# A change to a kernel

A Trainium2 kernel in raw Bass. Each change is traced through the code before it is run; then its result is given, and at the end why.

## The inputs

From the reference program:

~~~python
kernel_name = 'mk_metaformer_d2_conv_nhwc256_r4_c0e1d2'
~~~

The reference program's inputs, by name, type and shape:

~~~text
x: float32 [32, 16, 16, 64]
L0_conv_w1: float32 [3, 3, 64, 64]
L0_conv_b1: float32 [64]
L0_conv_w2: float32 [3, 3, 64, 64]
L0_conv_b2: float32 [64]
L0_ffn_router_w: float32 [8, 64]
L0_ffn_w1: float32 [8, 64, 64]
L0_ffn_b1: float32 [8, 64]
L0_ffn_w2: float32 [8, 64, 64]
L0_ffn_b2: float32 [8, 64]
L1_conv_Wd: float32 [8, 64, 64]
L1_conv_Wc: float32 [64, 512]
L1_conv_bc: float32 [64]
L1_ffn_Wr: float32 [64, 8]
L1_ffn_br: float32 [8]
L1_ffn_W1: float32 [8, 64, 64]
L1_ffn_b1: float32 [8, 64]
L1_ffn_g1: float32 [8, 64]
L1_ffn_be1: float32 [8, 64]
L1_ffn_m1: float32 [8, 64]
L1_ffn_v1: float32 [8, 64]
L1_ffn_W2: float32 [8, 64, 64]
L1_ffn_b2: float32 [8, 64]
L1_ffn_g2: float32 [8, 64]
L1_ffn_be2: float32 [8, 64]
L1_ffn_m2: float32 [8, 64]
L1_ffn_v2: float32 [8, 64]
L1_ffn_Wo: float32 [8, 64, 64]
L1_ffn_bo: float32 [8, 64]
~~~

## The kernel

This version passes the check below. Parts that the changes do not touch are left out, as marked.

~~~python
from contextlib import ExitStack
import concourse.bass as bass
from concourse import mybir
ALU = mybir.AluOpType
ACT = mybir.ActivationFunctionType
AX = mybir.AxisListType
F32 = mybir.dt.float32
F32R = mybir.dt.float32r
P = 128
B, H, W, C = 32, 16, 16, 64
E = 8
T = 4
# ... lines 13 to 15 left out
NB = NP // 2
T2 = 2 * T
NG = 4
GP = NP // NG
# ... lines 20 to 33 left out
def wait(eng, sem, value):
    if isinstance(value, int) and value <= 0:
        return
    eng.wait_ge(sem, value)
def rep(ap, axis, n):
    shape = list(ap.shape)
    shape[axis] = n
    return ap.broadcast_to(shape)
def metaformer_kernel(nc, a, out):
    ctx = ExitStack()
    with ctx:
        def sb(name, shape, dt=F32):
            return ctx.enter_context(nc.sbuf_tensor(name, shape, dt))
# ... lines 47 to 67 left out
        rank = sb("rank", [P, T2 * E])
        neg_half = sb("neg_half", [P, 16])
        pos_half = sb("pos_half", [P, 16])
        eps_vec = sb("eps_vec", [P, 2 * T2])
# ... lines 72 to 78 left out
        b2m = sb("b2m", [T2 * E, T2, C])
# ... lines 80 to 109 left out
        root = sb("root", [P, NP])
        Ac = sb("Ac", [P, NP, C])
        YZ = sb("YZ", [P, NP, 2, C])
        Zd = sb("Zd", [P, NP, P])
        Td = sb("Td", [P, NP, P])
        u_sum = sb("u_sum", [P, NP])
        u_own = sb("u_own", [P, NP, 2])
        z_own = sb("z_own", [P, NP, 2])
        yv = sb("yv", [C, 4, NP, 2])
        g1 = sb("g1", [C, NP * 2])
        g2 = sb("g2", [C, NP, 2])
        gsig = sb("gsig", [P, NP])
        gspread = sb("gspread", [P, NP, C])
        xc = sb("xc", [P, T2, C])
        xnb = sb("xnb", [P, 2, T2, C])
        xs = sb("xs", [P, 3, CH])
        scaled = sb("scaled", [P, 2, 2, 2, 2 * P])
        yTs = sb("yTs", [P, CH])
        yTf = sb("yTf", [P, 2, 2 * P])
        one1 = sb("one1", [P, T2 * E])
        m12 = sb("m12", [P, 6, T2])
        tmp, raw1, one2, diff = (bank[7][:, T2 * E * n:T2 * E * (n + 1)] for n in range(4, 8))
        both = sb("both", [P, T2 * E])
        cw = sb("cw", [P, T2 * E])
        cT = sb("cT", [T2 * E, 2, P])
        c_dram = nc.dram_tensor("c_dram", [NB, 2, E, CH], F32)
# ... lines 136 to 143 stand in the diff
        ln_sq = [Td_flat[:, 4 * P + T2 * (C + 1) * st:4 * P + T2 * (C + 1) * (st + 1)].rearrange("p (t c) -> p t c", c=C + 1)
                 for st in range(2)]
        fsum = sb("fsum", [P, T2, C])
        feat = Td_flat[:, 13 * P:15 * P].rearrange("p (j n) -> p j n", n=C)
        featT = Td[0:C, 0:4, :].rearrange("p i n -> p (i n)")
        fl = sb("fl", [P, 4, T, E])
        fm = sb("fm", [P, 4, T])
        whl = sb("whl", [P, T, 2, E], F32R)
        wT = sb("wT", [2 * E, T * P], F32R)
        wspread = YZ[:, :, :, :].rearrange("p (k i) t c -> p k (i t c)", k=KP).rearrange("p k (u t n) -> p k u t n", u=2, t=T)
        b2sel = sb("b2sel", [P, KP, 2, E])
        u16 = sb("u16", [2 * E, C])
        ctab = sb("ctab", [P, T * C])
        S = sem
        x_in = [S(f"x_in{g}") for g in range(NG)]
        x_first = [S(f"x_first{half}") for half in range(2)]
        w_gate, w_moe, w_conv, w_ffn, w_vec = S("w_gate"), S("w_moe"), S("w_conv"), S("w_ffn"), S("w_vec")
        consts, consts_v, zeroed = S("consts"), S("consts_v"), S("zeroed")
        vecs_ready, cols_ready = S("vecs_ready"), S("cols_ready")
        neg_shift_dup = S("neg_shift_dup")
        w_hi, router_ready, f2_scaled, b2_sel, diag_zero = (S(n) for n in ("w_hi", "router_ready", "f2_scaled", "b2_sel", "diag_zero"))
        own_zero = S("own_zero")
        bn_step, bn_pow, s2_spread = S("bn_step"), S("bn_pow"), S("s2_spread")
        conv_wT, conv_wTs, conv_v, conv_vs = S("conv_wT"), S("conv_wTs"), S("conv_v"), S("conv_vs")
        tok_stats_taken = S("tok_stats_taken")
        tok_mean_var = S("tok_mean_var")
# ... lines 170 to 213 left out
        moe_var_eps = S("moe_var_eps")
        moe_rstd_ready = S("moe_rstd_ready")
        moe_centred = S("moe_centred")
        moe_normed = S("moe_normed")
        moe_residual = S("moe_residual")
        tok_T = S("tok_T")
        tok_T_copied = S("tok_T_copied")
        logits_done = S("logits_done")
        route_step = S("route_step")
        route_tanh = S("route_tanh")
        c_T = S("c_T")
        bias_in = S("bias_in")
        c_copied = S("c_copied")
        c_written = S("c_written")
        c_spread = [S(f"c_spread{k}") for k in range(KP)]
        hidden_done = S("hidden_done")
        hidden_gelu = S("hidden_gelu")
        hidden_scaled = S("hidden_scaled")
        second_done = S("second_done")
        moe_y_copied = S("moe_y_copied")
        moe_y_back = S("moe_y_back")
        moe_added = S("moe_added")
        ln_summed = [S(f"ln_summed{st}") for st in range(2)]
        ln_centred = [S(f"ln_centred{st}") for st in range(2)]
        ln_squared = [S(f"ln_squared{st}") for st in range(2)]
        ln_var_ready = [S(f"ln_var_ready{st}") for st in range(2)]
# ... lines 240 to 245 stand in the diff
        conv_copied = S("conv_copied")
        mix_back_done = S("mix_back_done")
        mix_added = S("mix_added")
        ffn_T = S("ffn_T")
        ffn_T_copied = S("ffn_T_copied")
        batch_sum = S("batch_sum")
        rt_tensor = S("rt_tensor")
        rt_logits = S("rt_logits")
        rt_vector = S("rt_vector")
        rt_scalar = S("rt_scalar")
        rt_exp_table = S("rt_exp_table")
        rt_spread = S("rt_spread")
        rt_copied_vector = S("rt_copied_vector")
        rt_copied_scalar = S("rt_copied_scalar")
        const_added = S("const_added")
        layer1_done = S("layer1_done")
        layer1_relu = S("layer1_relu")
        layer2_done = S("layer2_done")
        layer2_scaled = S("layer2_scaled")
        layer3_done = S("layer3_done")
        ffn_y_copied = S("ffn_y_copied")
        ffn_y_back = S("ffn_y_back")
        ffn_added = S("ffn_added")
        stored = S("stored")
        x_dram = a["x"].rearrange("b h w c -> (b h w c)").rearrange("(i p n) -> p i n", p=P, n=T * C)
        o_dram = out.rearrange("b h w c -> (b h w c)").rearrange("(i p n) -> p i n", p=P, n=T * C)
        def blk(t, b):
            return t[:, bass.ds(2 * b, 2), :].rearrange("p i (t c) -> p (i t) c", c=C)
        STEPS = 2 * ROUNDS
        def ns_group(n):
            return 2 * (n // STEPS) + n % 2
        def ns_last(n):
            return n % STEPS >= STEPS - 2
        def z_moves(n):
            return sum(not ns_last(m) for m in range(n))
        GRAM_BANK, Y0_BANK = (0, 1, 6, 6), (2, 3, 6, 6)
        HP = NP // 2
        COL_ZU, COL_W, COL_C1, COL_C2 = 0, 2 * NP, 4 * NP, 6 * NP
        COL_VECS = 8 * NP
        def halves(j):
# ... lines 286 to 291 stand in the diff
            for half in range(2):
                first = slice(GP // 2 * half, GP // 2 * (half + 1))
                sp.dma_start(x[:, first, :], x_dram[:, first, :]).then_inc(x_first[half], 16)
            for g in range(1, NG):
                sp.dma_start(x[:, GP * g:GP * (g + 1), :], x_dram[:, GP * g:GP * (g + 1), :]).then_inc(x_in[g], 16)
            sp.dma_start(gw1[:, :], a["L0_conv_w1"][1, 1]).then_inc(w_gate, 16)
            sp.dma_start(gw2[:, :], a["L0_conv_w2"][1, 1]).then_inc(w_gate, 16)
            sp.wait_ge(zeroed, 2)
            for name in VECS:
                sp.dma_start(vec_rows[ROW[name]:ROW[name] + KP, :],
                             a[name].rearrange("(k two) h -> k (two h)", two=2)).then_inc(w_vec, 16)
            for half in range(2):
                s = slice(C * half, C * (half + 1))
                sp.dma_start(vec_rows[ROW_GB1:ROW_GB1 + 1, s], a["L0_conv_b1"].rearrange("(a c) -> a c", a=1)).then_inc(w_vec, 16)
                sp.dma_start(vec_rows[ROW_GB2:ROW_GB2 + 1, s], a["L0_conv_b2"].rearrange("(a c) -> a c", a=1)).then_inc(w_vec, 16)
                sp.dma_start(vec_rows[ROW_ROUTER:ROW_B1, s], a["L0_ffn_router_w"]).then_inc(w_vec, 16)
                sp.dma_start(vec_rows[ROW_B1:NROWS, s], a["L0_ffn_b1"]).then_inc(w_vec, 16)
                sp.dma_start(vec_rows[ROW_BC:ROW_BC + 1, s], a["L1_conv_bc"].rearrange("(a c) -> a c", a=1)).then_inc(w_vec, 16)
            for half in range(2):
                s = slice(C * half, C * (half + 1))
                sp.dma_start(w1f[s, :].rearrange("p (e h) -> p e h", e=E), a["L0_ffn_w1"].rearrange("e c h -> c e h")).then_inc(w_moe, 16)
                sp.dma_start(w2[s, :, :], a["L0_ffn_w2"].rearrange("e h c -> h e c")).then_inc(w_moe, 16)
                sp.dma_start(wd[s, :, :], a["L1_conv_Wd"].rearrange("(k two) c e -> two c k e", two=2)[half]).then_inc(w_conv, 16)
            for th in range(2):
                for it in range(T):
                    first = T * E * th + it
                    sp.dma_start(b2m[first:first + T * (E - 1) + 1:T, T * th + it, :], a["L0_ffn_b2"]).then_inc(w_moe, 16)
            sp.dma_start(wc[:, :, :], a["L1_conv_Wc"].rearrange("o (d e) -> o d e", d=8)).then_inc(w_conv, 16)
            for half in range(2):
                s = slice(C * half, C * (half + 1))
# ... lines 322 to 328 left out
            sp.dma_start(br[:, :], rep(a["L1_ffn_br"].rearrange("(a e) -> a e", a=1), 0, P)).then_inc(w_ffn, 16)
            for b in range(NB):
# ... lines 331 to 333 left out
                for k in range(KP):
                    wait(sp, hidden_scaled, KP * (b - 2) + k + 1)
                    wait(sp, c_spread[k], 32 * b)
                    for th in range(2):
                        sp.dma_start(spread[b % 2][halves(th), 2 * k:2 * k + 2, :, :].rearrange("p e i n -> p (e i n)"),
                                     rep(c_dram.ap()[b, th, 2 * k:2 * k + 2].rearrange("(a e) n -> a (e n)", a=1), 0, C)).then_inc(c_spread[k], 16)
# ... lines 340 to 345 left out
        def pair_of(product, n):
            if product == "layer1":
                at = 2 * n - 1 + max(0, (n - 3) // 4) if n else 0
            elif product == "layer2":
                at = 2 * n + 2 + max(0, (n - 2) // 4)
            else:
                at = 9 * n + 13
            return pair[(3, 1, 0)[at % 3]]
        @block.gpsimd
        def _(pool):
            g = nc.gpsimd
            g.memset(neg_half[:, :], -0.5).then_inc(consts, 1)
            g.memset(pos_half[:, :], 0.5).then_inc(consts, 1)
            g.memset(eps_vec[:, 0:T2], EPS_C).then_inc(consts, 1)
            g.memset(eps_vec[:, T2:2 * T2], EPS_T).then_inc(consts, 1)
# ... lines 361 to 380 left out
            for tile, value, step in ((two_ident, 1.0, (0, -C)), (two_ident15, 1.5, (0, -C)), (half_mean, 1.0 / B, (0, -C, C))):
                for base in step:
# ... lines 383 to 390 left out
            def tok_rstd(gr):
                pool.wait_ge(tok_mean_var, gr + 1)
                wait(pool, tok_rstd_ready, gr)
                g.tensor_scalar(veps[:, :], mv2[:, gr % 2, :, 1], EPS_C, None, ALU.add).then_inc(tok_var_eps, 1)
                pool.wait_ge(tok_var_eps, gr + 1)
                wait(pool, tok_normed, gr)
                g.tensor_tensor(rstd[:, :], veps[:, :], neg_half[:, :], ALU.pow).then_inc(tok_rstd_ready, 1)
            def centre_rows(gr):
# ... lines 399 to 401 left out
                g.tensor_tensor(xcc[gr % 2][:, :, :], xn[:, GP * gr:GP * (gr + 1), :],
                                rep(rmean[:, gr % 2, :].rearrange("p (n o) -> p n o", o=1), 2, M), ALU.subtract).then_inc(rows_centred, 1)
# ... lines 404 to 414 left out
            g.tensor_tensor(root[:, :], trm[:, :], pos_half[:, :], ALU.pow).then_inc(root_trace, 1)
# ... lines 416 to 421 left out
            for i, n in enumerate("12"):
                g.tensor_scalar(bn_t[:, 2 * i, :], col("L1_ffn_v" + n), EPS_BN, None, ALU.add).then_inc(bn_step, 1)
            for i in range(2):
                pool.wait_ge(bn_step, i + 1)
                g.tensor_tensor(bn_t[:, 2 * i + 1, :], bn_t[:, 2 * i, :], neg_half[:, 0:KP], ALU.pow).then_inc(bn_pow, 1)
            for i, (n, bn) in enumerate((("1", bn1), ("2", bn2))):
                pool.wait_ge(bn_pow, i + 1)
                k = 2 + 4 * i
                g.tensor_tensor(bn[:, 0, :], bn_t[:, 2 * i + 1, :], col("L1_ffn_g" + n), ALU.mult).then_inc(bn_step, 1)
                g.tensor_tensor(bn_t[:, 2 * i, :], col("L1_ffn_b" + n), col("L1_ffn_m" + n), ALU.subtract).then_inc(bn_step, 1)
                pool.wait_ge(bn_step, k + 2)
                g.tensor_tensor(bn_t[:, 2 * i + 1, :], bn_t[:, 2 * i, :], bn[:, 0, :], ALU.mult).then_inc(bn_step, 1)
                pool.wait_ge(bn_step, k + 3)
                g.tensor_tensor(bn[:, 1, :], bn_t[:, 2 * i + 1, :], col("L1_ffn_be" + n), ALU.add).then_inc(bn_step, 1)
            pool.wait_ge(bn_step, 10)
            g.tensor_scalar(bn2[:, 2, :], bn2[:, 1, :], -1.0, None, ALU.mult).then_inc(bn_step, 1)
            def moe_x1(b):
# ... lines 439 to 442 left out
                gb = rep(gate[:, 2 * b:2 * b + 2, :].rearrange("p i (o c) -> p i o c", o=1), 2, T)
                g.tensor_tensor(gx, gx, gb, ALU.mult).then_inc(gated, 1)
                pool.wait_ge(gated, b)
                g.tensor_tensor(blk(x, b), blk(x, b), blk(xn, b), ALU.add).then_inc(x1_ready, 1)
            def moe_rstd(b):
# ... lines 448 to 451 left out
                g.tensor_scalar(veps[:, 0:T2], mv[:, 0:T2, 1], EPS_T, None, ALU.add).then_inc(moe_var_eps, 1)
                pool.wait_ge(moe_var_eps, b + 1)
                wait(pool, moe_normed, b)
                g.tensor_tensor(rstd[:, 0:T2], veps[:, 0:T2], neg_half[:, 0:T2], ALU.pow).then_inc(moe_rstd_ready, 1)
            def moe_sub(b):
# ... lines 457 to 459 left out
                g.tensor_tensor(xc[:, :, :], blk(x, b), rep(mv[:, 0:T2, 0].rearrange("p (n o) -> p n o", o=1), 2, C),
                                ALU.subtract).then_inc(moe_centred, 1)
            def moe_mult(b):
# ... lines 463 to 468 left out
                g.tensor_tensor(xnb[:, b % 2].rearrange("p (t i) c -> p t i c", i=2), xc[:, :, :].rearrange("p (i t) c -> p t i c", i=2),
                                rep(rstd[:, 0:T2].rearrange("p (i t o) -> p t i o", i=2, o=1), 3, C), ALU.mult).then_inc(moe_normed, 1)
            def moe_resid(b):
                if b >= NB:
                    return
                pool.wait_ge(moe_normed, b + 1)
                xb = blk(x, b).rearrange("p (i t) c -> p t i c", i=2)
                g.tensor_tensor(xb, xb, xnb[:, b % 2].rearrange("p (t i) c -> p t i c", i=2), ALU.add).then_inc(moe_residual, 1)
            moe_x1(1)
            moe_rstd(0)
            moe_x1(2)
            moe_rstd(1)
            moe_resid(0)
            moe_x1(3)
            moe_rstd(2)
            moe_sub(2)
            moe_mult(2)
            moe_resid(1)
            moe_x1(4)
            moe_rstd(3)
            moe_sub(3)
            moe_mult(3)
            moe_resid(2)
            for b in range(NB):
                moe_x1(b + 5)
                moe_resid(b + 3)
                moe_rstd(b + 4)
                moe_sub(b + 4)
                moe_mult(b + 4)
# ... lines 498 to 509 stand in the diff
                    g.tensor_tensor(fsum[:, :, :], fsum[:, :, :], ln_x[:, 1, b % 2], ALU.add).then_inc(batch_sum, 1)
            for st in range(2):
                g.memset(ln_sq[st][:, :, C:C + 1], EPS_T if st else EPS_C).then_inc(ln_eps, 1)
# ... lines 513 to 525 stand in the diff
                g.tensor_tensor(x[:, bass.ds(2 * b, 2), :], x[:, bass.ds(2 * b, 2), :], ct, ALU.add).then_inc(const_added, 1)
        @block.vector
        def _(dve):
            v = nc.vector
            def over(col, n, c=C):
                return rep(col.rearrange("p (n o) -> p n o", o=1), 2, c)
            v.memset(z_own[:, :, :], 0.0).then_inc(own_zero, 1)
            v.memset(b2sel[:, :, :, :], 0.0).then_inc(own_zero, 1)
            def tok_stats(gr):
                dve.wait_ge(x_in[gr] if gr else x_first[0], 16)
                xg = x[:, GP * gr:GP * (gr + 1), :].rearrange("p i (t c) -> p (i t) c", c=C)
                wait(dve, tok_mean_var, gr)
                for t in range(16):
                    if gr == 0 and t == 8:
                        dve.wait_ge(x_first[1], 16)
                    last = v.bn_stats(stats[:, t, :], xg[:, t, :])
                last.then_inc(tok_stats_taken, 1)
                dve.wait_ge(tok_stats_taken, gr + 1)
                wait(dve, tok_var_eps, gr - 1)
                wait(dve, tok_centred, gr - 1)
                for t in range(16):
                    last = v.bn_aggr(mv2[:, gr % 2, t, :], stats[:, t, :])
                last.then_inc(tok_mean_var, 1)
            def tok_sub(gr):
                xg = x[:, GP * gr:GP * (gr + 1), :].rearrange("p i (t c) -> p (i t) c", c=C)
                ng = xn[:, GP * gr:GP * (gr + 1), :].rearrange("p i (t c) -> p (i t) c", c=C)
                dve.wait_ge(tok_mean_var, gr + 1)
                v.tensor_tensor(ng, xg, over(mv2[:, gr % 2, :, 0], 16), ALU.subtract).then_inc(tok_centred, 1)
            def tok_mult(gr):
# ... lines 555 to 557 left out
                v.tensor_tensor(ng, ng, over(rstd[:, :], 16), ALU.mult).then_inc(tok_normed, 1)
                dve.wait_ge(tok_normed, gr + 1)
                wait(dve, row_mean, gr)
                v.tensor_reduce(rsum[:, :], xn[:, GP * gr:GP * (gr + 1), :], AX.X, ALU.add).then_inc(row_sum, 1)
                dve.wait_ge(row_sum, gr + 1)
                wait(dve, rows_centred, gr - 1)
                v.tensor_scalar(rmean[:, gr % 2, :], rsum[:, :], 1.0 / M, None, ALU.mult).then_inc(row_mean, 1)
            def cov(gr):
                dve.wait_ge(trace_done, gr + 1)
                gs = slice(GP * gr, GP * (gr + 1))
                v.reciprocal(rtrace[:, gs], bank[7][:, gs]).then_inc(trace_read, 1)
                v.tensor_scalar(trm[:, gs], bank[7][:, gs], 1.0 / M, None, ALU.mult).then_inc(trace_all if gr == NG - 1 else trace_read, 1)
                dve.wait_ge(trace_read, 2 * gr + 1)
                dve.wait_ge(gram_done, gr + 1)
                for j in range(2):
                    gram = bank[GRAM_BANK[gr]][halves(j), :].rearrange("p (i n) -> p i n", n=P)[:, :, halves(j)]
                    last = v.tensor_tensor(Ac[halves(j), gs, :], gram, over(rtrace[halves(j), gs], GP), ALU.mult)
                last.then_inc(A_ready, 1)
                dve.wait_ge(A_ready, gr + 1)
                v.scalar_tensor_tensor(out=YZ[:, gs, 1, :], in0=Ac[:, gs, :], scalar=-0.5, in1=rep(two_ident15[:, :].rearrange("p (o n) -> p o n", o=1), 1, GP),
                                       op0=ALU.mult, op1=ALU.add).then_inc(Z0_ready, 1)
# ... lines 579 to 584 left out
            def row_sums(gr):
                gs = slice(GP * gr, GP * (gr + 1))
                dve.wait_ge(ns_YZ_copied, STEPS * (gr // 2) + STEPS - 1 + gr % 2)
                v.tensor_reduce(u_sum[:, gs], YZ[:, gs, 0, :], AX.X, ALU.add).then_inc(u_summed, 1)
                dve.wait_ge(u_summed, gr + 1)
                own = rep(same_img[:, 0:P:C].rearrange("p (o n) -> p o n", o=1), 1, GP)
                v.tensor_tensor(u_own[:, gs, :], over(u_sum[:, gs], GP, 2), own, ALU.mult).then_inc(u_split, 1)
# ... lines 592 to 598 left out
            def moe_aggr(b):
                dve.wait_ge(moe_slot_stats, T2 * (b + 1))
                wait(dve, moe_var_eps, b)
                wait(dve, moe_centred, b)
                for t in range(T2):
                    last = v.bn_aggr(mv[:, t, :], stats[:, t, :])
                last.then_inc(moe_mean_var, 1)
            def moe_stats(b):
                for t in range(T2):
                    moe_stat(b, t)
                moe_aggr(b)
            def moe_sub(b):
                dve.wait_ge(moe_mean_var, b + 1)
                wait(dve, moe_normed, b)
                v.tensor_tensor(xc[:, :, :], blk(x, b), over(mv[:, 0:T2, 0], T2), ALU.subtract).then_inc(moe_centred, 1)
            def moe_mult(b):
# ... lines 615 to 619 left out
                v.tensor_tensor(xnb[:, u].rearrange("p (t i) c -> p t i c", i=2), xc[:, :, :].rearrange("p (i t) c -> p t i c", i=2),
                                rep(rstd[:, 0:T2].rearrange("p (i t o) -> p t i o", i=2, o=1), 3, C), ALU.mult).then_inc(moe_normed, 1)
            ROUTE = 16
            def route(b, part, ahead=NB):
                base = ROUTE * b
                lg = bank[7][:, 0:T2 * E]
                mx = lambda i: m12[:, i, :]
                by_e = lambda flat: flat.rearrange("p (h e r) -> p h r e", h=2, e=E)
                bc = lambda col: rep(col.rearrange("p (h r o) -> p h r o", h=2, o=1), 3, E)
                TT = v.tensor_tensor
                def step(n, after):
                    dve.wait_ge(route_step, base + after)
                if part == 0:
                    dve.wait_ge(logits_done, b + 1)
                    v.tensor_reduce(mx(0), by_e(lg), AX.X, ALU.max).then_inc(route_step, 1)
                    moe_stat(ahead, 0)
                    step(2, 1)
                    TT(by_e(raw1), by_e(lg), bc(mx(0)), ALU.is_equal).then_inc(route_step, 1)
                    moe_stat(ahead, 1)
                    step(3, 2)
                    TT(raw1, raw1, rank[:, :], ALU.mult).then_inc(route_step, 1)
                    moe_stat(ahead, 2)
                    step(4, 3)
                    v.tensor_reduce(mx(2), by_e(raw1), AX.X, ALU.max).then_inc(route_step, 1)
                    moe_stat(ahead, 3)
                    step(5, 4)
                    TT(by_e(one1[:, :]), by_e(raw1), bc(mx(2)), ALU.is_equal).then_inc(route_step, 1)
                    moe_stat(ahead, 4)
                    step(6, 5)
                    v.scalar_tensor_tensor(out=tmp, in0=one1[:, :], scalar=-3.0e38, in1=lg, op0=ALU.mult, op1=ALU.add).then_inc(route_step, 1)
                    moe_stat(ahead, 5)
                    step(7, 6)
                    v.tensor_reduce(mx(1), by_e(tmp), AX.X, ALU.max).then_inc(route_step, 1)
                    step(8, 7)
# ... lines 654 to 656 left out
                if part == 1:
                    step(10, 9)
                    TT(one2, one2, rank[:, :], ALU.mult).then_inc(route_step, 1)
                    moe_stat(ahead, 6)
                    step(11, 10)
                    v.tensor_reduce(mx(3), by_e(one2), AX.X, ALU.max).then_inc(route_step, 1)
                    moe_stat(ahead, 7)
                    step(12, 11)
                    TT(by_e(one2), by_e(one2), bc(mx(3)), ALU.is_equal).then_inc(route_step, 1)
                    step(13, 12)
                    TT(diff, one2, one1[:, :], ALU.subtract).then_inc(route_step, 1)
                    TT(both[:, :], one1[:, :], one2, ALU.add).then_inc(route_step, 1)
                if part == 2:
                    dve.wait_ge(route_tanh, b + 1)
                    step(15, 14)
                    TT(by_e(diff), by_e(diff), bc(mx(5)), ALU.mult).then_inc(route_step, 1)
                    step(16, 15)
                    wait(dve, c_T, b)
                    TT(cw[:, :], diff, both[:, :], ALU.add).then_inc(route_step, 1)
            def moe_add(b):
                dve.wait_ge(moe_y_back, b + 1)
                dve.wait_ge(moe_residual, b + 1)
                xb = x[:, 2 * b:2 * b + 2, :].rearrange("p i n -> p (i n)")
                v.tensor_tensor(xb, xb, bank[7 if b == NB - 1 else 6], ALU.add).then_inc(moe_added, 1)
            def moe_scale(b, k):
                N = KP * b + k
                dve.wait_ge(c_spread[k], 32 * (b + 1))
                dve.wait_ge(hidden_gelu, 2 * N + 2)
                wait(dve, second_done, N - 1)
                v.tensor_tensor(scaled[:, N % 2].rearrange("p u i n -> p i u n"),
                                pair[N % 2][:, :, :].rearrange("p i (u n) -> p i u n", u=2),
                                spread[b % 2][:, 2 * k:2 * k + 2, :, :].rearrange("p u i n -> p i u n"), ALU.mult).then_inc(hidden_scaled, 1)
            def ln_start(st, b):
                if st:
                    dve.wait_ge(mix_added, b + 1)
                else:
                    dve.wait_ge(moe_added, b + 1)
                v.tensor_reduce(ln_sum[:, st, b % 2, :], blk(x, b), AX.X, ALU.add).then_inc(ln_summed[st], 1)
                dve.wait_ge(ln_summed[st], b + 1)
                wait(dve, ln_squared[st], b - 1)
                wait(dve, ln_normed[st], b - 1)
                v.scalar_tensor_tensor(out=ln_c[:, st, b % 2], in0=over(ln_sum[:, st, b % 2, :], T2), scalar=-1.0 / C, in1=blk(x, b),
                                       op0=ALU.mult, op1=ALU.add).then_inc(ln_centred[st], 1)
# ... lines 700 to 712 stand in the diff
                dve.wait_ge(mix_back_done, b + 1)
                xb = x[:, 2 * b:2 * b + 2, :].rearrange("p i n -> p (i n)")
                v.tensor_tensor(xb, xb, bank[7], ALU.add).then_inc(mix_added, 1)
            def ns_t(n):
                gr = ns_group(n)
                dve.wait_ge(ns_ZY, n + 1)
                for j in range(2):
                    p = bank[gr % 2][halves(j), 0:GP * C].rearrange("p (i c) -> p i c", c=C)
                    i15 = rep(two_ident15[halves(j), :].rearrange("p (o n) -> p o n", o=1), 1, GP)
                    last = v.scalar_tensor_tensor(out=on_diag(Td, gr, j), in0=p, scalar=-0.5, in1=i15, op0=ALU.mult, op1=ALU.add)
                last.then_inc(ns_T_ready, 1)
            def y_terms(h):
                hs = slice(HP * h, HP * (h + 1))
                dve.wait_ge(u_summed, 2 * h + 2)
                for j in range(2):
                    v.tensor_scalar(yv[:, 1, hs, j], u_sum[halves(j), hs], 1.5 / C, None, ALU.mult).then_inc(y_terms_ready, 1)
                dve.wait_ge(root_trace, 1)
                for j in range(2):
                    v.tensor_copy(yv[:, 0, hs, j], root[halves(j), hs]).then_inc(y_terms_ready, 1)
            def z_columns(h):
                hs = slice(HP * h, HP * (h + 1))
                dve.wait_ge(zu_done, h + 1)
                for j in range(2):
                    c0 = COL_ZU + 2 * HP * h + j
                    v.tensor_copy(z_own[halves(j), hs, j], bank[4][0:C, c0:c0 + 2 * HP - 1:2]).then_inc(zu_split, 1)
            def y_final(h):
                cs_ = slice(2 * HP * h, 2 * HP * (h + 1))
# ... lines 740 to 742 left out
                v.scalar_tensor_tensor(out=yf[:, 2, cs_], in0=bank[4][0:C, COL_W + 2 * HP * h:COL_W + 2 * HP * (h + 1)],
                                       scalar=-0.5 / C, in1=yf[:, 1, cs_], op0=ALU.mult, op1=ALU.add).then_inc(y_ready, 1)
                dve.wait_ge(y_ready, 2 * h + 1)
                v.tensor_tensor(yf[:, 3, cs_], yf[:, 2, cs_], yf[:, 0, cs_], ALU.mult).then_inc(y_ready, 1)
            def gate_rows(h):
                hs = slice(HP * h, HP * (h + 1))
                dve.wait_ge(conv2_tanh, h + 1)
                for j in range(2):
                    v.tensor_scalar(gsig[halves(j), hs], g2[:, hs, j], 0.5, 0.5, ALU.mult, ALU.add).then_inc(gate_rows_ready, 1)
                dve.wait_ge(gate_rows_ready, 3 * h + 2)
                v.tensor_tensor(gspread[:, hs, :], over(gsig[:, hs], HP), rep(two_ident[:, :].rearrange("p (o c) -> p o c", o=1), 1, HP),
                                ALU.mult).then_inc(gate_rows_ready, 1)
# ... lines 755 to 785 left out
            v.tensor_scalar(half_gb2[:, :], cols[0:C, ROW_GB2:ROW_GB2 + 1], 0.5, None, ALU.mult).then_inc(cols_ready, 1)
# ... lines 787 to 803 left out
            for half in range(2):
                flat = b2sel[halves(half), :, :, :].rearrange("p k s e -> p (k s e)")
                step = 2 * E + 2
                for part in range(2):
                    first = E * part + half
                    v.tensor_copy(flat[:, first:first + (KP - 1) * step + 1:step], bn2[halves(half), 1, :]).then_inc(b2_sel, 1)
# ... lines 810 to 814 left out
            gb = rep(gate[:, 0:2, :].rearrange("p i (o c) -> p i o c", o=1), 2, T)
            v.tensor_tensor(gx, gx, gb, ALU.mult).then_inc(first_x1, 1)
            dve.wait_ge(first_x1, 1)
            v.tensor_tensor(blk(x, 0), blk(x, 0), blk(xn, 0), ALU.add).then_inc(first_x1, 1)
# ... lines 819 to 825 left out
            for j in range(2):
                s2 = bank[6][halves(j), :].rearrange("p (k n) -> p k n", n=P)[:, :, halves(j)]
                v.tensor_tensor(f2[halves(j), :, :], f2[halves(j), :, :], s2, ALU.mult).then_inc(f2_scaled, 1)
# ... lines 829 to 849 left out
                if b == NB - 2:
                    ln_start(0, 0)
                moe_scale(b, 2)
                if b:
                    moe_add(b - 1)
                if b + 2 < NB:
                    route(b + 2, 0, b + 4)
                moe_scale(b, 3)
                if b + 2 < NB:
                    route(b + 2, 1, b + 4)
                if b + 4 < NB:
                    moe_aggr(b + 4)
            b = NB - 1
            moe_scale(b, 0)
            ln_vars(0, 0)
            moe_scale(b, 1)
            ln_start(0, 1)
            ln_mult(0, 0)
            moe_scale(b, 2)
            moe_add(b - 1)
            ln_vars(0, 1)
            moe_scale(b, 3)
            ln_start(0, 2)
            ln_mult(0, 1)
            moe_add(b)
            ln_vars(0, 2)
# ... lines 876 to 881 stand in the diff
                    mix_add(b - 1)
                    ln_start(1, b - 1)
                if b + 3 < NB:
# ... lines 885 to 890 stand in the diff
            dve.wait_ge(rt_tensor, 1)
            rstep(R_U16, v.tensor_tensor(u16[:, :], bank[4][0:2 * E, 0:C], bo[:, :], ALU.add))
            dve.wait_ge(rt_tensor, 2)
            rstep(R_FEAT, v.tensor_copy(feat[:, :, :].rearrange("p t c -> p (t c)"), bank[0][:, 0:T * C]))
            dve.wait_ge(rt_tensor, 3)
            rstep(R_FEATT, v.tensor_copy(featT[:, :], bank[1][0:C, :]))
            dve.wait_ge(rt_logits, 1)
            brb = rep(br[:, :].rearrange("p (o e) -> p o e", o=1), 1, T)
            rstep(R_LOG, v.tensor_tensor(fl[:, 0], bank[0][:, 0:T * E].rearrange("p (t e) -> p t e", t=T), brb, ALU.add))
            dve.wait_ge(rt_vector, R_LOG)
            rstep(R_MAX, v.tensor_reduce(fm[:, 0, :], fl[:, 0], AX.X, ALU.max))
            dve.wait_ge(rt_vector, R_MAX)
            rstep(R_SUB, v.tensor_tensor(fl[:, 1], fl[:, 0], over(fm[:, 0, :], T, E), ALU.subtract))
            dve.wait_ge(rt_scalar, 1)
            rstep(R_SUM, v.tensor_reduce(fm[:, 1, :], fl[:, 2], AX.X, ALU.add))
            dve.wait_ge(rt_vector, R_SUM)
            rstep(R_REC, v.reciprocal(fm[:, 2, :], fm[:, 1, :]))
            dve.wait_ge(rt_vector, R_REC)
            rstep(R_W, v.tensor_tensor(fl[:, 3], fl[:, 2], over(fm[:, 2, :], T, E), ALU.mult))
            dve.wait_ge(rt_vector, R_W)
            rstep(R_WH, v.tensor_copy(whl[:, :, 0, :], fl[:, 3]))
            dve.wait_ge(rt_vector, R_WH)
            rstep(R_WL, v.tensor_tensor(whl[:, :, 1, :], fl[:, 3], whl[:, :, 0, :].bitcast(F32), ALU.subtract))
            def spread_in(k):
                dve.wait_ge(rt_spread, k + 1)
                v.tensor_copy(wspread[:, k].rearrange("p u t n -> p (u t n)"), bank[4][:, :]).then_inc(rt_copied_vector, 1)
            def ffn_scale(n):
# ... lines 918 to 924 left out
                for u in range(2):
                    h = pair_of("layer2", n)[:, u, :].rearrange("p (j n) -> p j n", j=2)
                    w = rep(wspread[:, k, u].rearrange("p (o t) n -> p o (t n)", o=1), 1, 2)
                    v.scalar_tensor_tensor(out=hid2[:, n % 2, u, :].rearrange("p (j n) -> p j n", j=2), in0=h,
                                           scalar=neg_shift2[:, k, u:u + 1], in1=w, op0=ALU.max, op1=ALU.mult).then_inc(layer2_scaled, 1)
            def ffn_add(b):
# ... lines 931 to 933 left out
                v.tensor_tensor(xb, xb, pair_of("back", b)[:, 0, :], ALU.add).then_inc(ffn_added, 1)
# ... lines 935 to 946 left out
        def _(act_e):
# ... lines 948 to 974 left out
            def gate_relu(h):
                cs_ = slice(2 * HP * h, 2 * HP * (h + 1))
# ... lines 977 to 979 left out
            def gate_tanh(h):
                cs_ = slice(2 * HP * h, 2 * HP * (h + 1))
# ... lines 982 to 1024 left out
            ns_copy(11)
            def evac_x(b):
                act_e.wait_ge(tok_T, b + 1)
                wait(act_e, hidden_done, KP * (b - 2))
                s.activation(xs[:, b % 3, :], bank[6], ACT.Copy).then_inc(tok_T_copied, 1)
            def tanh(b):
                act_e.wait_ge(route_step, 16 * b + 8)
                wait(act_e, route_step, 16 * (b - 1) + 15)
                s.activation(m12[:, 5, :], m12[:, 4, :], ACT.Tanh, scale=0.5).then_inc(route_tanh, 1)
            def c_copy(b):
                act_e.wait_ge(c_T, b + 1)
                wait(act_e, c_written, 16 * (b - 1))
                wait(act_e, second_done, KP * (b - 2) + 1)
                s.activation(cT[:, b % 2, :], bank[7][0:T2 * E, P:2 * P], ACT.Copy, scale=0.5).then_inc(c_copied, 1)
            def evac_y(b):
                act_e.wait_ge(second_done, KP * (b + 1))
                wait(act_e, moe_y_back, b)
                s.activation(yTs[:, :].rearrange("p (h n) -> p h n", h=2), pair[2][:, :, 0:2 * P], ACT.Copy).then_inc(moe_y_copied, 1)
            def gelu(b, k):
                N = KP * b + k
                act_e.wait_ge(hidden_done, N + 1)
                for u in range(2):
                    h = pair[N % 2][:, :, 2 * P * u:2 * P * (u + 1)]
                    e = ROW_B1 + 2 * k + u
                    s.activation(h, h, ACT.Gelu, bias=cols[:, e:e + 1]).then_inc(hidden_gelu, 1)
            def ln_square(st, b):
# ... lines 1051 to 1056 stand in the diff
                src = bank[6][:, :].rearrange("p (t i r w) -> p i r w t", t=T, i=2, r=H)
                for j in range(2):
                    dst = xp[:, b % 2, 1:H + 1, j, 1:W + 1].rearrange("p r (w t) -> p r w t", t=T)
                    last = s.activation(dst, src[:, j], ACT.Copy)
                last.then_inc(mix_padded, 1)
            def mix_bias(b):
                act_e.wait_ge(conv_done, b + 1)
                wait(act_e, mix_back_done, b - 1)
                for i in range(2):
                    src = pair[2 * (b % 2)][:, i, 0:2 * P].rearrange("p (r j q u) -> p u j r q", r=H, j=2, u=2)
                    for u in range(2):
                        last = s.activation(cvs[:, b % 2, i, u, :].rearrange("p (j r q) -> p j r q", j=2, r=H), src[:, u], ACT.Identity,
                                            bias=cols[:, ROW_BC:ROW_BC + 1])
                last.then_inc(conv_copied, 1)
            def ffn_in(b):
                act_e.wait_ge(ffn_T, b + 1)
                s.activation(xs_ffn[:, b, :], bank[2 + b % 2][:, :], ACT.Copy).then_inc(ffn_T_copied, 1)
            act_e.wait_ge(conv_v, 1)
            s.activation(vconv[:, :, :], bank[7][:, :].rearrange("p (d o) -> p d o", d=8), ACT.Copy).then_inc(conv_vs, 1)
            gate_relu(1)
            gate_tanh(1)
            evac_x(0)
            evac_x(1)
            gate_out(1)
            tanh(0)
            c_copy(0)
            for b in range(NB):
                gelu(b, 0)
                if b == 0:
                    tanh(1)
                if b + 2 < NB:
                    evac_x(b + 2)
                if b == NB - 1:
                    ln_square(0, 0)
                gelu(b, 1)
                if b:
                    evac_y(b - 1)
                if b + 1 < NB:
                    c_copy(b + 1)
                gelu(b, 2)
                if b == NB - 1:
                    ln_square(0, 1)
                gelu(b, 3)
                if b + 2 < NB:
                    tanh(b + 2)
            act_e.wait_ge(consts_v, 1)
            mix_pad(0)
            evac_y(NB - 1)
            ln_square(0, 2)
# ... lines 1106 to 1118 stand in the diff
            def first_relu(n):
                k = n % KP
                act_e.wait_ge(layer1_done, n + 1)
                wait(act_e, layer2_done, n - 1)
                s.activation(hid1[:, n % 2, :, :], pair_of("layer1", n)[:, :, :], ACT.Relu, scale=bn1[:, 0, k:k + 1],
                             bias=bn1[:, 1, k:k + 1]).then_inc(layer1_relu, 1)
            def evac_f(b):
                act_e.wait_ge(layer3_done, KP * (b + 1))
                wait(act_e, ffn_y_back, b)
                s.activation(yTf[:, :, :], pair[2][:, :, 0:2 * P], ACT.Copy).then_inc(ffn_y_copied, 1)
            act_e.wait_ge(bn_step, 11)
            first_relu(0)
            act_e.wait_ge(rt_vector, R_SUB)
            s.activation(fl[:, 2], fl[:, 1], ACT.Exp).then_inc(rt_scalar, 1)
            first_relu(1)
            act_e.wait_ge(rt_tensor, 4)
            s.activation(wT[:, :], bank[1][0:2 * E, :], ACT.Copy).then_inc(rt_scalar, 1)
            for i in range(2):
                act_e.wait_ge(rt_spread, 2 * i + 2)
                s.activation(wspread[:, 2 * i + 1].rearrange("p u t n -> p (u t n)"), bank[5][:, :], ACT.Copy).then_inc(rt_copied_scalar, 1)
            for n in range(2, KP * NB):
                first_relu(n)
                if n > KP and n % KP == 1:
                    evac_f(n // KP - 1)
            evac_f(NB - 1)
        @block.tensor
        def _(pe):
# ... lines 1146 to 1157 left out
            def gram(gr):
# ... lines 1159 to 1161 left out
                for i in range(GP):
                    cs_ = slice(P * i, P * (i + 1))
# ... lines 1164 to 1207 left out
            def gate_conv2(h):
                cs_ = slice(2 * HP * h, 2 * HP * (h + 1))
# ... lines 1210 to 1272 left out
            for k in range(KP):
                last = t.transpose(bank[6][:, P * k:P * (k + 1)], rep(bn2[:, 0, k:k + 1], 1, P), ident[:, :])
# ... lines 1275 to 1289 left out
            def moe_logits(b):
                pe.wait_ge(tok_T_copied, b + 1)
                wait(pe, c_copied, b)
                o = bank[7][:, 0:T2 * E].rearrange("p (h e i u) -> p h u i e", h=2, e=E, i=2)
# ... lines 1294 to 1296 left out
            def moe_c(b):
                pe.wait_ge(route_step, 16 * (b + 1))
                t.transpose(bank[7][0:T2 * E, P:2 * P], cw[:, :], ident[:, :]).then_inc(c_T, 1)
# ... lines 1300 to 1343 left out
            def mix_x(b):
                pe.wait_ge(ln_normed[0], b + 1)
# ... lines 1346 to 1351 left out
            def ffn_x(b):
                if b < NB - 1:
                    pe.wait_ge(ln_normed[1], b + 1)
# ... lines 1355 to 1438 left out
            def ffn1(n):
# ... lines 1440 to 1444 left out
                elif n > KP and k == 3:
# ... lines 1446 to 1484 left out
            pe.wait_ge(batch_sum, NB - 2)
            for q in range(2):
                t.matmul(bank[0][:, 0:T * C], half_mean[:, :], fsum[:, q:T2:2, :],
                         start=(q == 0), stop=False)
            for b in (NB - 2, NB - 1):
                if b == NB - 1:
                    pe.wait_ge(ln_last_normed, 1)
                else:
                    pe.wait_ge(ln_normed[1], b + 1)
                for q in range(2):
                    last = t.matmul(bank[0][:, 0:T * C], half_mean[:, :], ln_x[:, 1, b % 2, q:T2:2, :],
# ... lines 1496 to 1514 left out
            def weights_out(k):
                for u in range(2):
                    one = rep(sel[0:2 * E, k, C * u:C * u + 1], 1, P)
# ... lines 1518 to 1569 left out
~~~

## The check

Each version is built for the chip and then run in the instruction-level simulator with its race detector on. The run must end, and the outputs must be finite and agree with the reference within bounds. A version can fail by a data race, a semaphore race, a deadlock, NaN or inf, wrong values, a read of memory that it has not written, or a refusal by the build. The simulator fills memory that was never written with NaN and refuses most reads of bytes that still belong to an earlier tile. The race detector takes semaphore waits and drains, with what follows from them, as order. Queue order serves between TensorE's matmuls and transposes, except in the row-tile case below; on another engine it does not order a compute instruction's write after an earlier compute instruction's read, whatever the distance. It also counts as data races, when nothing orders them, two engines on one PSUM bank and 32-partition quadrant, reads included; two matmuls from different row tiles of one tiling mode into one bank and quadrant; and two Pool instructions in which different Q7 cores both read or both write the same 16 partitions, the cores being counted from each operand's start partition. A wait on an engine's compute instruction covers its earlier compute instructions. Most reads of SBUF or PSUM bytes last written under another tensor's name are refused, padding included.

## Change 1, to the kernel above

~~~diff
--- before.py
+++ after.py
@@ -136,8 +136,8 @@
         xp = sb("xp", [P, 2, PADH, 2, PADW])
         cvs = sb("cvs", [P, 2, 2, 2, P])
         ln_sum = sb("ln_sum", [P, 2, 2, T2])
-        ln_var = sb("ln_var", [P, 2, 2, T2])
-        ln_rstd = sb("ln_rstd", [P, 2, 2, T2])
+        ln_var, ln_std, ln_inv, ln_half, ln_mean_std, ln_rstd = (
+            sb(name, [P, 2, 2 * T2]) for name in ("ln_var", "ln_std", "ln_inv", "ln_half", "ln_mean_std", "ln_rstd"))
         ln_c = Zd[:, :, :].rearrange("p (s v i) (u c) -> p s v (i u) c", s=2, v=2, c=C)
         ln_x = YZ[:, :, :, :].rearrange("p (s v i) t c -> p s v (i t) c", s=2, v=2)
         Td_flat = Td[:, :, :].rearrange("p i n -> p (i n)")
@@ -240,6 +240,8 @@
         ln_rstd_ready = [S(f"ln_rstd_ready{st}") for st in range(2)]
         ln_normed = [S(f"ln_normed{st}") for st in range(2)]
         ln_last_normed, ln_eps = S("ln_last_normed"), S("ln_eps")
+        ln_std_ready, ln_inv_ready, ln_half_ready, ln_mean_std_ready, ln_rstd_both = (
+            S(n) for n in ("ln_std_ready", "ln_inv_ready", "ln_half_ready", "ln_mean_std_ready", "ln_rstd_both"))
         mix_T = S("mix_T")
         mix_padded = S("mix_padded")
         conv_done = S("conv_done")
@@ -286,6 +288,11 @@
             return slice(C * j, C * (j + 1))
         def on_diag(t, gr, j):
             return t[halves(j), GP * gr:GP * (gr + 1), halves(j)]
+        def ln_slots(st, b):
+            return b % 2, slice(T2 * st, T2 * (st + 1))
+        def ln_both(step):
+            first, last = (0 if step + 3 < NB else 1), (2 if step >= 1 else 1)
+            return (step + 1) % 2, slice(T2 * first, T2 * last)
         block = ctx.enter_context(nc.Block())
         @block.sync
         def _(sp):
@@ -498,12 +505,14 @@
             def ln_scale(st, b):
                 pool.wait_ge(ln_var_ready[st], b + 1)
                 wait(pool, ln_normed[st], b - 1)
-                g.tensor_tensor(ln_rstd[:, st, b % 2, :], ln_var[:, st, b % 2, :], neg_half[:, 0:T2], ALU.pow).then_inc(ln_rstd_ready[st], 1)
+                u, at = ln_slots(st, b)
+                g.tensor_tensor(ln_rstd[:, u, at], ln_var[:, u, at], neg_half[:, 0:T2], ALU.pow).then_inc(ln_rstd_ready[st], 1)
             def ffn_normed(b):
-                pool.wait_ge(ln_rstd_ready[1], b + 1)
+                pool.wait_ge(ln_rstd_both, b + 2)
                 wait(pool, ffn_T, b - 1)
+                u, at = ln_slots(1, b)
                 xc_ = ln_c[:, 1, b % 2].rearrange("p (i t) c -> p t i c", i=2)
-                rs_ = rep(ln_rstd[:, 1, b % 2, :].rearrange("p (i t o) -> p t i o", i=2, o=1), 3, C)
+                rs_ = rep(ln_rstd[:, u, at].rearrange("p (i t o) -> p t i o", i=2, o=1), 3, C)
                 g.tensor_tensor(ln_x[:, 1, b % 2].rearrange("p (t i) c -> p t i c", i=2), xc_, rs_, ALU.mult).then_inc(ln_normed[1], 1)
                 if b < NB - 2:
                     pool.wait_ge(ln_normed[1], b + 1)
@@ -513,13 +522,8 @@
             ln_scale(0, 0)
             ln_scale(0, 1)
             ln_scale(0, 2)
-            for b in range(NB + 1):
-                if b + 3 < NB:
-                    ln_scale(0, b + 3)
-                if b >= 1:
-                    ln_scale(1, b - 1)
-                if 1 <= b < NB:
-                    ffn_normed(b - 1)
+            for b in range(NB - 1):
+                ffn_normed(b)
             pool.wait_ge(rt_vector, R_CTAB)
             ct = rep(ctab[:, :].rearrange("p (o n) -> p o n", o=1), 1, 2)
             with g.Fori(0, NB) as b:
@@ -700,13 +704,37 @@
             def ln_vars(st, b):
                 dve.wait_ge(ln_squared[st], b + 1)
                 dve.wait_ge(ln_eps, st + 1)
-                wait(dve, ln_rstd_ready[st], b - 1)
-                v.tensor_reduce(ln_var[:, st, b % 2, :], ln_sq[st], AX.X, ALU.add).then_inc(ln_var_ready[st], 1)
+                if st == 0 and b in (2, 3, 4):
+                    dve.wait_ge(ln_rstd_ready[0], b - 1)
+                wait(dve, ln_rstd_both, b - 4 if st == 0 else b)
+                u, at = ln_slots(st, b)
+                v.tensor_reduce(ln_var[:, u, at], ln_sq[st], AX.X, ALU.add).then_inc(ln_var_ready[st], 1)
+            def ln_chain(step):
+                u, at = ln_both(step)
+                dve.wait_ge(ln_std_ready, step + 1)
+                v.reciprocal(ln_inv[:, u, at], ln_std[:, u, at]).then_inc(ln_inv_ready, 1)
+                dve.wait_ge(ln_inv_ready, step + 1)
+                v.scalar_tensor_tensor(out=ln_half[:, u, at], in0=ln_var[:, u, at], scalar=0.5, in1=ln_inv[:, u, at],
+                                       op0=ALU.mult, op1=ALU.mult).then_inc(ln_half_ready, 1)
+                dve.wait_ge(ln_half_ready, step + 1)
+                v.scalar_tensor_tensor(out=ln_mean_std[:, u, at], in0=ln_std[:, u, at], scalar=0.5, in1=ln_half[:, u, at],
+                                       op0=ALU.mult, op1=ALU.add).then_inc(ln_mean_std_ready, 1)
+                dve.wait_ge(ln_mean_std_ready, step + 1)
+                if step + 3 < NB:
+                    dve.wait_ge(ln_normed[0], step + 2)
+                wait(dve, ln_normed[1], step - 2)
+                v.reciprocal(ln_rstd[:, u, at], ln_mean_std[:, u, at]).then_inc(ln_rstd_both, 1)
             def ln_mult(st, b):
-                dve.wait_ge(ln_rstd_ready[st], b + 1)
+                if st:
+                    dve.wait_ge(ln_rstd_both, b + 2)
+                elif b < 3:
+                    dve.wait_ge(ln_rstd_ready[0], b + 1)
+                else:
+                    dve.wait_ge(ln_rstd_both, b - 2)
                 wait(dve, ffn_T if st else mix_T, b - 1)
+                u, at = ln_slots(st, b)
                 xc_ = ln_c[:, st, b % 2].rearrange("p (i t) c -> p t i c", i=2)
-                rs_ = rep(ln_rstd[:, st, b % 2, :].rearrange("p (i t o) -> p t i o", i=2, o=1), 3, C)
+                rs_ = rep(ln_rstd[:, u, at].rearrange("p (i t o) -> p t i o", i=2, o=1), 3, C)
                 v.tensor_tensor(ln_x[:, st, b % 2].rearrange("p (t i) c -> p t i c", i=2), xc_, rs_,
                                 ALU.mult).then_inc(ln_last_normed if st else ln_normed[0], 1)
             def mix_add(b):
@@ -876,6 +904,8 @@
             for b in range(NB + 1):
                 if b + 3 < NB:
                     ln_start(0, b + 3)
+                if b >= 1:
+                    ln_chain(b - 1)
                 if b + 2 < NB:
                     ln_mult(0, b + 2)
                 if 1 <= b <= NB:
@@ -885,6 +915,7 @@
                     ln_vars(0, b + 3)
                 if 1 <= b <= NB:
                     ln_vars(1, b - 1)
+            ln_chain(NB)
             ln_mult(1, NB - 1)
             def rstep(n, ins):
                 ins.then_inc(rt_vector, 1)
@@ -1051,6 +1082,14 @@
                 act_e.wait_ge(ln_centred[st], b + 1)
                 wait(act_e, ln_var_ready[st], b)
                 s.activation(ln_sq[st][:, :, 0:C], ln_c[:, st, b % 2], ACT.Square, scale=0.125).then_inc(ln_squared[st], 1)
+            def ln_root(step):
+                if step + 3 < NB:
+                    act_e.wait_ge(ln_var_ready[0], step + 4)
+                if step >= 1:
+                    act_e.wait_ge(ln_var_ready[1], step)
+                wait(act_e, ln_mean_std_ready, step - 1)
+                u, at = ln_both(step)
+                s.activation(ln_std[:, u, at], ln_var[:, u, at], ACT.Sqrt).then_inc(ln_std_ready, 1)
             def mix_pad(b):
                 act_e.wait_ge(mix_T, b + 1)
                 wait(act_e, conv_done, b - 1)
@@ -1106,13 +1145,15 @@
             for b in range(NB + 3):
                 if b + 1 < NB:
                     mix_pad(b + 1)
+                if 1 <= b < NB + 2:
+                    ln_root(b - 1)
                 if b + 3 < NB:
                     ln_square(0, b + 3)
                 if b < NB:
                     mix_bias(b)
                 if 1 <= b < NB + 1:
                     ln_square(1, b - 1)
-                if b == NB - 1:
+                if b == NB + 1:
                     s.activation(fm[:, 3, :], neg_half[:, 0:T], ACT.Exp).then_inc(rt_exp_table, 1)
                 if b >= 3:
                     ffn_in(b - 3)
~~~

### Trace

**Step 1. Hunks in order.**
- H1: `ln_var`, `ln_std`, `ln_inv`, `ln_half`, `ln_mean_std`, `ln_rstd` become six `[P, 2, 16]` tensors, 128 B per partition each; before there were two such sizes.
- H2: five new semaphores.
- H3: `ln_slots` and `ln_both` index helpers.
- H4: Pool `ln_scale` is re-indexed; `ffn_normed` waits `ln_rstd_both` instead of `ln_rstd_ready[1]`.
- H5: the Pool loop loses `ln_scale(0, b+3)` and all `ln_scale(1, ·)`, and runs `ffn_normed(0..6)`.
- H6: DVE `ln_vars` waits change; `ln_chain` is new; `ln_mult` waits change.
- H7 and H8: `ln_chain(b-1)` in the DVE loop, `ln_chain(NB)` before `ln_mult(1, NB-1)`.
- H9 and H10: ACT `ln_root` is new and placed after `mix_pad`; the dummy Exp moves from b=7 to b=9.

**Step 2. Indices.** `x_dram` has 524288/(128·256) = 16 rows, so NP=16, NB=8, T2=8. Step s handles (st 0, b=s+3) and (st 1, b=s-1); both have slot (s+1)%2. Step 0 gives slot 1, columns 0:8. Steps 1 to 4 give 0:16. Steps 5 to 8 give 8:16, because `step + 3 < NB` is false. This matches `ln_slots`, and every column read has a writer under its own name. The growth is 512 B; no total can be formed.

**Step 3. Arithmetic and legality.** `ln_vars` yields var+eps. The chain computes 1/(0.5·std + 0.5·var/std), one Newton refinement of the root, so rstd is right. All operands are SBUF fp32 at partition 0, on DVE and ACT. Sqrt is a ScalarE function. No value fault.

**Step 4. Counts.** Can a wait ask for a value never reached? The chain runs steps 0..7 in the loop and 8 after it, so `ln_rstd_both` ends at 9. `ln_mult(1,7)` waits 9. `ffn_normed(6)` waits 8. `ln_mult(0,7)` waits 5, which is step 4. `ln_root` runs for ACT b=1..9, nine times. `ln_rstd_ready[0]` ends at 3, and its largest shown wait is 3. All are reachable.

**Step 5. Deadlock.** ACT b=1 has `mix_pad(2)`, then `ln_root(0)` waiting `ln_var_ready[0]` ≥ 4, given by `ln_vars(0,3)` in DVE trip 0; that needs `ln_square(0,3)` from ACT b=0. DVE trip 1 then runs `ln_chain(0)`.

Middle trip b=4: `ln_root(3)` needs `ln_vars(0,6)` and `ln_vars(1,2)`, both DVE trip 3, fed by squares in ACT trip 3. `mix_pad(5)` needs `ln_mult(0,5)`, DVE trip 3, after chain(2), whose root is in ACT trip 3.

Last: `ln_root(8)` at ACT b=9 needs `ln_vars(1,7)`, fed by `ln_square(1,7)` at b=8. No cycle in the printed lines. The PE order of `ffn_x` against `mix_x` and conv is left out, and `ffn_normed` now comes about one trip later.

**Step 6. Reuse of the small tensors.** `ln_var` column reuse: `ln_vars(0,2..4)` waits the `ln_scale` reader two back. `ln_vars(0,5)` waits `ln_rstd_both` ≥ 1, which is step 0; `ln_vars(1,b)` waits b, which is step b-1. `ln_std` is rewritten by ACT after `ln_mean_std_ready` ≥ step-1, covering step-2's readers. `ln_inv` and `ln_half` reuse is covered by the chain's own earlier waits.

`ln_mean_std` at step s follows the reciprocal of step s-2: `ln_vars(1, s-1)` in trip s waits `ln_rstd_both` ≥ s-1, which is exactly that. `ln_rstd` waits `ln_normed[0]` ≥ s+2 and `ln_normed[1]` ≥ s-2, its readers two back. These places are ordered.

**Step 7. What left with the removed Pool instructions?** `ln_rstd_ready[1]` was incremented by Pool's `ln_scale(1,b)`. The old DVE `ln_mult(1,7)` waited for it at 8; the old Pool order at b=8 put `ln_scale(1,7)` after everything in `ffn_normed(5)` and `ffn_normed(6)`. A wait on that instruction covered Pool's earlier reads. Now the wait is `ln_rstd_both` ≥ 9, incremented by DVE itself.

**Step 8. Which Pool access needed that cover?** For b < NB-2, `ffn_normed` ends with `g.tensor_tensor(fsum..., ln_x[:, 1, b % 2], ALU.add)`. With b=5 it reads `ln_x[:, 1, 1]`. `ln_mult(1,7)` writes `ln_x[:, st, b % 2]`, which is `ln_x[:, 1, 1]`: the same bytes.

Which DVE waits cover fsum(5)? It is issued after `ffn_normed(5)`'s multiply, which raises `ln_normed[1]` to 6. Chain(8) waits `ln_normed[1]` ≥ 6, and `ln_start(1,7)` also waits 6; both stop one Pool instruction short. `ln_mult(1,7)` waits `ffn_T` ≥ 6, met by `ffn_x(5)`, which itself waits `ln_normed[1]` ≥ 6. Cover needs 7 (`ffn_normed(6)`) or `batch_sum` 6, and the printed wait on `batch_sum` is on PE, for the feature sum.

**Step 9. An indirect route?** `ln_root(8)` on ACT precedes `ffn_in(6)`, so the `ffn_T` ≥ 7 wait does not come before it. The route left is `mix_add(7)` waiting `mix_back_done` ≥ 8: if PE issued `ffn_x(6)` before mix_back(7), that wait would cover fsum(5). Those PE lines are left out. ACT takes `ffn_in(b-3)` at the end of trip b, so `ffn_in(6)` is in trip 9, while `mix_bias(7)` is in trip 7; no printed line gives the order needed.

**Step 10. The same pair inside Pool.** `ffn_normed(6)` writes slot 0, read by fsum(4). Pool waited `ln_normed[1]` ≥ 6 in call 5, after fsum(4), so that is ordered. The `fsum` accumulation is ordered by the same waits. Only the final handover from Pool to DVE is open.

**Step 11. Remaining places.** The moved Exp writes `fm[:, 3, :]`, which no printed line reads. `ln_c[:, 1, 1]` rewritten by `ln_start(1,7)` is covered by `ln_normed[1]` ≥ 6.

**Step 12. Weighing.** Counts, arithmetic and slot reuse hold. The fault is an unordered Pool read (fsum at b=5) and DVE write (`ln_mult(1,7)`) of `ln_x[:, 1, 1]`, formerly ordered through `ln_scale(1,7)`. In time the read likely finishes first, so values would be right, but the race detector goes by waits. A hidden PE order could still close it. The expected result is a reported data race.

Verdict before the run: it fails with a data race (chance of passing: 30 in 100).

### Result

The version failed with a data race.

~~~text
RaceCondition: Single-core race (core 0)
WRITE(YZ) without proper synchronization with prior op READ(YZ) which is Pool instruction #135, but this WRITE is only synchronized with Pool instructions through #134.
Prior Instruction I-564 :  PL TensorTensor wait:S[ln_normed1]>=6 out=[dt.float32@fsum_set:[[512, 128], [1, 512]]] in=[dt.float32@fsum_set:[[512, 128], [1, 512]], dt.float32@YZ_set+1536:[[2048, 128], [1, 512]]] op=AluOpType.add  update:S[batch_sum]++1
Current Instruction I-1807 : DVE TensorTensor wait:S[ffn_T]>=6 out=[dt.float32@YZ_set+1536:[[2048, 128], [1, 512]]] in=[dt.float32@Zd_set+1536:[[2048, 128], [64, 4], [256, 2], [1, 64]], dt.float32@ln_rstd_set+24:[[32, 128], [1, 4], [4, 2], [0, 64]]] op=AluOpType.mult  update:S[ln_last_normed]++1
~~~

## Trying a fix

Steps 7 and 8 found this fault. Prior Pool I-564 (#135), waiting `ln_normed1`>=6, is the `fsum` add of b=5; current DVE I-1807 is `ln_mult(1, 7)`, both on `YZ_set+1536`, covered only through #134. The writer needs `batch_sum` at 6.

~~~diff
--- before.py
+++ after.py
@@ -728,4 +728,5 @@
                 if st:
                     dve.wait_ge(ln_rstd_both, b + 2)
+                    dve.wait_ge(batch_sum, NB - 2)
                 elif b < 3:
                     dve.wait_ge(ln_rstd_ready[0], b + 1)
~~~

The `fsum` adds for b=0 to 5 raise `batch_sum` to 6, so the new wait covers exactly the Pool read named. Only `ln_mult(1, NB - 1)` takes that branch. The b=5 add needs only `ln_normed[1]` at 6, so no cycle arises, and PE already waits for the same count. No space is added. What remains is a second fault, masked so far, in the later order of PE or in left-out lines that relied on the removed Pool work. Chance of passing: 84 in 100.

The patched version passed the check.

The run confirms that the added wait orders the named pair and that no other fault is reported; the patched version was not run on a chip. The patch cures the fault: `batch_sum` at 6 is the b=5 add's own increment. The count is not the only one that serves: `ln_normed[1]` at 7, raised after that add in Pool's queue, would cover it too, as step 8 says. The patch keeps all of the change and gives up only the overlap of that add with `ln_mult(1, NB - 1)`, which was the race. The second fault that the forecast allowed for did not show.

## Why change 1 failed

The rule from the check's statement decides: a wait on an engine's compute instruction covers its earlier compute instructions, not later ones. Before the change, `ln_mult(1, 7)` waited `ln_rstd_ready[1]` at 8, raised by Pool's `ln_scale(1, 7)`, queued after the add. The Trainium skill's overview calls unsynchronised access by independent engines a real hazard; whether the DVE write could overtake the add on a chip has not been run.

The trace in hindsight. The verdict before the run was right. Steps 7 and 8 decided it: step 7 asked what went with the removed `ln_scale(1,7)`, and step 8 named the bytes, the missing count and how far the remaining waits reach.

Step 9 rested on left-out PE lines; the result settles that no hidden route through `mix_back_done` orders the pair. Step 12's remark that the read likely finishes first is a guess, not run. Step 5's deadlock doubt is settled for the simulator by the patched version's pass, since that version differs only by the added wait.

To carry over. When work moves off an engine and a consumer's wait on that engine goes with it, list the earlier accesses on that engine which the old wait covered and which touch bytes that the consumer or the work behind it will use in conflict, those queued after the last increment that is still waited for included. For each, find an order that remains, direct or through another engine, or add one.
